# A change to a kernel

A Trainium2 kernel in raw Bass. Each change is traced through the code before it is run; then its result is given, and at the end why.

## The inputs

From the reference program:

~~~python
kernel_name = 'mk_gps_d1_gnn_r8_5b1157'
~~~

The reference program's inputs, by name, type and shape:

~~~text
x: float32 [1250, 768]
src: int32 [40000]
dst: int32 [40000]
edge_type_3: int32 [40000]
L0_gnn_W1: float32 [3, 768, 768]
L0_gnn_q1: float32 [768, 4]
L0_gnn_k1: float32 [768, 4]
L0_gnn_b1: float32 [768]
L0_gnn_W2: float32 [3, 768, 768]
L0_gnn_q2: float32 [768, 1]
L0_gnn_k2: float32 [768, 1]
L0_gnn_b2: float32 [768]
L0_mix_W_qkv: float32 [768, 2304]
L0_mix_b_qkv: float32 [2304]
L0_mix_W_out: float32 [768, 768]
L0_mix_b_out: float32 [768]
L0_ffn_weight_t: int8 [768, 768]
L0_ffn_bias: float32 [768]
~~~

## The kernel

This version passes the check below. Parts that the changes do not touch are left out, as marked.

~~~python
from contextlib import ExitStack
import concourse.bass as bass
from concourse import mybir
F32 = mybir.dt.float32
F16 = mybir.dt.float16
BF16 = mybir.dt.bfloat16
I32 = mybir.dt.int32
I8 = mybir.dt.int8
U16 = mybir.dt.uint16
ALU = mybir.AluOpType
ACT = mybir.ActivationFunctionType
AX = mybir.AxisListType
ds = bass.ds
P = 128
N = 1250
D = 768
E = 40000
R = 3
H = 4
HD = D // H
K6 = D // P
NB = -(-N // P)
NPAD = NB * P
TAIL = N - (NB - 1) * P
WD = 42
WK = WD * R
NW = -(-N // WD)
ND = NW * WD
DB = 3 * WD
NDB = ND // DB
DTAIL = N - (NDB - 1) * DB
ET = 125
NT = E // ET
NP = NT // 2
CW = 384
# ... lines 36 to 41 stand in the diff
BIG = -1e30
GW = 2 * DB
NG = ND // GW
M2_0 = 1
KEEP = 12800
WT_TILES = 2 * R * K6
PW = 25
OHS = 4
MAGIC = 12582912.0
def build(nc, x, src, dst, et, W1, q1, k1, b1, W2, q2, k2, b2, Wqkv, bqkv, Wo, bo, wf, bf, W1t, W2t, out):
    ctx = ExitStack()
    with ctx:
        def sem(name):
            return ctx.enter_context(nc.semaphore(name))
        base = 16512
        used = [base]
        def keep(name, shape, dt, size):
            n = size
            for s in shape[1:]:
                n *= s
            t = nc.alloc_sbuf_tensor_at(name, shape, dt, offset=used[0])
            used[0] += -(-n // 32) * 32
            return t
        def place(name, shape, dt, offset):
            return nc.alloc_sbuf_tensor_at(name, shape, dt, offset=base + KEEP + -(-offset // 32) * 32)
        ident = keep("ident", [P, P], F32, 4)
        ident16 = keep("ident16", [P, P], F16, 2)
        iota_s = keep("iota_s", [P, ND], F16, 2)
        iota_k = keep("iota_k", [P, WK], F16, 2)
        neg_w = keep("neg_w", [P, NW], F32, 4)
        kcol = keep("kcol", [P, NB, R * H], F32, 4)
        kcol_leak = keep("kcol_leak", [P, NB, R * H], F32, 4)
        mkt = keep("mkt", [P, H, NW], F32, 4)
        stat = keep("stat", [P, 2, 2, 6], F32, 4)
        mv = keep("mv", [P, 2, 2], F32, 4)
        rstd = keep("rstd", [P, 2, 1], F32, 4)
# ... lines 78 to 83 stand in the diff
        zm = keep("zm", [P, K6, 2 * K6], F32, 4)
        wqk_hi = keep("wqk_hi", [P, K6, 2 * R * H], F16, 2)
        wqk_lo = keep("wqk_lo", [P, K6, 2 * R * H], F16, 2)
        wqk2_hi = keep("wqk2_hi", [P, K6, 2 * R], F16, 2)
        wqk2_lo = keep("wqk2_lo", [P, K6, 2 * R], F16, 2)
        keyT = keep("keyT", [P, 2 * NT], F32, 4)
        srcT = keep("srcT", [P, 2 * NT], F32, 4)
        assert used[0] <= base + KEEP, used
        xt_hi = place("xt_hi", [P, K6, NPAD], F16, 0)
        xt_lo = place("xt_lo", [P, K6, NPAD], F16, 15360)
        wst = [place(f"wst{j}", [P, K6, CW], F32, 30720 + 9216 * j) for j in range(2)]
        w_hi = [place(f"w_hi{j}", [P, K6, CW], F16, 49152 + 4608 * j) for j in range(2)]
        w_lo = [place(f"w_lo{j}", [P, K6, CW], F16, 58368 + 4608 * j) for j in range(2)]
        X = place("X", [P, NB, D], F32, 67584)
        KF = place("KF", [P, NB, D], F32, 98304)
        V = place("V", [P, NB, K6, P + 1], F32, 129024)
        QF = place("QF", [P, K6, NPAD], F32, 159984)
        xn = [place(f"xn{j}", [P, D], F32, 159984 + 3072 * j) for j in range(2)]
        ev_t = [place(f"ev_t{j}", [P, CW], F32, 166400 + 1536 * j) for j in range(2)]
        ev_m = [place(f"ev_m{j}", [P, CW], F32, 169600 + 1536 * j) for j in range(2)]
        yt_hi = place("yt_hi", [P, K6, NPAD], F16, 98304)
        yt_lo = place("yt_lo", [P, K6, NPAD], F16, 98304 + 15360)
# ... lines 106 to 124 left out
        CT = place("CT", [P, NB, R, ND], U16, 124160)
# ... lines 126 to 159 left out
        he = place("he", [P, NDB, HD + 1], F32, 53760)
        he_z = place("he_z", [P, NDB, 1], F32, 123296)
        he_m = place("he_m", [P, NDB, HD], F32, 61536)
        he_e = place("he_e", [P, NDB, HD], F32, 115616)
        b1_bc = place("b1_bc", [P, D], F32, 69216)
        x2 = [place(f"x2_{r}", [P, NB, XR2], F16, (70784, 0, 30784)[r]) for r in range(R)]
        qb2 = [place(f"qb2_{j}", [P, 2, R, GW], F32, 101568 + 6048 * j) for j in range(2)]
        v2 = [place(f"v2_{j}", [P, GW], F32, 113664 + 1024 * j) for j in range(2)]
        p2 = [place(f"p2_{j}", [P, GW], F32, 115712 + 1024 * j) for j in range(2)]
        ph2 = [place(f"ph2_{j}", [P, GW + 4], F16, 117760 + 512 * j) for j in range(2)]
        pl2 = [place(f"pl2_{j}", [P, GW + 4], F16, 118784 + 512 * j) for j in range(2)]
        ot = [place(f"ot{j}", [P, D], F32, (67712, 119808)[j]) for j in range(2)]
        ac = [place(f"ac{j}", [P, D], F32, 61568 + 3072 * j) for j in range(2)]
        oz = [place(f"oz{j}", [P, 2], F32, 122880 + 32 * j) for j in range(2)]
# ... lines 174 to 178 left out
        al_2 = place("al_2", [32, R, 1, WD], F32, 117888)
        al2_2 = place("al2_2", [32, R, 1, WD], F32, 118400)
        mx_2 = place("mx_2", [32, 1, WD], F32, 118912)
# ... lines 182 to 195 stand in the diff
            return nc.dram_tensor(name, shape, dt, kind="Internal").ap()
        acc_d = scratch("acc_d", (NPAD, D), F32)
        xr_d = scratch("xr_d", (H, R, NB, P, 2 * HD), F16)
        x2_d = scratch("x2_d", (R, NB, P, 2 * D), F16)
# ... lines 200 to 202 left out
        tab_d = scratch("tab_d", (1, 4 * 32), I32)
        tq_d = scratch("tq_d", (2, R * H, ND), F32)
        tq2_d = scratch("tq2_d", (2, R, ND), F32)
        h_d = scratch("h_d", (ND, D), F32)
        y_d = scratch("y_d", (ND, D), F32)
        def sub(t, i):
            v = t[:, ds(i, 1)]
            if len(v.shape) == 2:
                return v
            names = "abcd"[:len(v.shape) - 2]
            return v.rearrange(f"p o {' '.join(names)} -> p (o {names[0]}) {' '.join(names[1:])}")
# ... lines 214 to 217 left out
        mv_done = sem("mv_done")
        vare_done = sem("vare_done")
        rstd_done = sem("rstd_done")
# ... lines 221 to 287 left out
        v_step = sem("v_step")
        x_done = sem("x_done")
        p_done = sem("p_done")
        phi_done = sem("phi_done")
        plo_done = sem("plo_done")
        mm_done = sem("mm_done")
# ... lines 294 to 307 left out
        q2b_in = [sem(f"q2b_in{j}") for j in range(2)]
        ac_in = [sem(f"ac_in{j}") for j in range(2)]
        o_step = sem("o_step")
# ... lines 311 to 324 stand in the diff
            out += [Wo[:, c * CW:(c + 1) * CW] for c in range(2)]
            out += [W1[r, :, c * CW:(c + 1) * CW] for r in range(R) for c in range(2)]
            return [w.rearrange("(k p) n -> p k n", p=P) for w in out]
# ... lines 328 to 373 left out
        def load_h(sp, hf):
            sp.dma_start(hn[hf][0:DB, :, :], h_d[:, hf * CW:(hf + 1) * CW].rearrange("(b p) n -> p b n", p=DB)).then_inc(hn_in[hf], 16)
        def store_x2(sp, m, i, j):
            r, hf = m // 2, m % 2
            sp.dma_start(x2_d[r, ds(i, 1), :, :].rearrange("o p (s n) -> p (o s) n", s=2)[:, :, hf * CW:(hf + 1) * CW],
                         ev2[j][:, :, :]).then_inc(ev_out[j], 16)
        def load_q2(sp, g):
            sp.dma_start(qb2[g % 2][:, :, :, :].rearrange("p s r d -> p (s r) d"),
                         tq2_d[:, :, g * GW:(g + 1) * GW].rearrange("s r d -> (s r) d").unsqueeze(0).to_broadcast([P, 2 * R, GW])
                         ).then_inc(q2b_in[g % 2], 16)
        def store_y(sp, g):
# ... lines 385 to 394 stand in the diff
            for a, arr in enumerate((src, dst, et)):
                rows = arr.rearrange("(t e) -> t e", e=ET)
                sp.dma_start(e_int[:, 0:2, a, :], rows[0:2 * P, :].rearrange("(c p) e -> p c e", p=P)).then_inc(e_in, 16)
                sp.dma_start(e_int[0:NT - 2 * P, 2, a, :], rows[2 * P:NT, :]).then_inc(e_in, 16)
            sp.wait_ge(consts_done, 1)
            sp.dma_start(X[:, 0:NB - 1, :], x[0:(NB - 1) * P, :].rearrange("(b p) d -> p b d", p=P)).then_inc(x_in, 16)
            sp.dma_start(X[0:TAIL, NB - 1, :], x[(NB - 1) * P:N, :]).then_inc(x_in, 16)
            sp.dma_start(bk_bc[:, :], bqkv[D:3 * D].unsqueeze(0).to_broadcast([P, 2 * D])).then_inc(bias_in, 16)
            sp.dma_start(bq_col[:, :], bqkv[0:D].rearrange("(k p) -> p k", p=P), allow_slow_non_contiguous=True).then_inc(bias_in, 16)
            sp.dma_start(bsum[:, :], bo.unsqueeze(0).to_broadcast([P, D])).then_inc(bias_in, 16)
            sp.dma_start(b2_bc0[:, :], b2.unsqueeze(0).to_broadcast([P, D])).then_inc(bias_in, 16)
# ... lines 406 to 440 left out
            for r in range(R):
                rows = kq_d[R * H + r * H:R * H + (r + 1) * H, 0:ND]
# ... lines 443 to 514 left out
            for m in range(2 * R):
                if 2 <= m + 2 < 2 * R:
                    weights_load2(m + 2)
                if m == M2_0 + 3:
                    for j in range(2):
                        sp.wait_ge(ev_out[j], 16 * (R * NB + m * NB // 2) + 16)
                    sp.dma_start(x2[0][:, :, 0:2 * D], x2_d[0].rearrange("b p n -> p b n")).then_inc(x2_in[0], 16)
                with sp.Fori(0, NB // 2) as ii:
                    if M2_0 <= m < M2_0 + 3:
                        for jw in range(2):
                            w = 2 * (NB // 2 * (m - M2_0) + ii) + jw
                            sp.wait_ge(mk2_step, 2 * w + 1)
                            sp.dma_start(mb2[jw][0:WK, :], mb_d[ds(w, 1), :, :].rearrange("o p n -> (o p) n")).then_inc(mb_in[jw], 16)
# ... lines 528 to 539 left out
            for r in range(1, R):
                sp.dma_start(x2[r][:, :, 0:2 * D], x2_d[r].rearrange("b p n -> p b n")).then_inc(x2_in[r], 16)
            for g in range(NG):
                if g >= 2:
                    sp.wait_ge(v_step, V2_0 + 2 * (g - 1) * R * NB)
                    load_q2(sp, g)
                if g >= 1:
                    sp.wait_ge(o_step, 8 * g)
                for b in range(2):
# ... lines 549 to 568 stand in the diff
            pool.memset(ident[:, :], 0.0)
# ... lines 570 to 576 stand in the diff
                               pattern=[[-1, P]], channel_multiplier=1).then_inc(consts_done, 1)
            pool.wait_ge(consts_done, 3)
            pool.tensor_copy(ident16[:, :], ident[:, :]).then_inc(consts_done, 1)
            pool.iota(wlo[:, :], [[WK - 1, 2]], base=0, channel_multiplier=WK, allow_small_or_imprecise_dtypes=True)
            pool.iota(tix[:, 0, :].rearrange("p (t u) -> p t u", u=2), [[1, NP], [0, 2]], base=1, channel_multiplier=0, allow_small_or_imprecise_dtypes=True)
            pool.iota(tix[:, 1, :].rearrange("p (t u) -> p t u", u=2), [[1, NP], [0, 2]], base=1000, channel_multiplier=0, allow_small_or_imprecise_dtypes=True)
            pool.affine_select(out=ltri[:, :], in_=ones[0:32, 0:32], compare_op=ALU.is_gt, fill=0.0, base=0,
                               pattern=[[1, 32]], channel_multiplier=-1).then_inc(e_const, 1)
            def w_lo_part(c):
                pool.wait_ge(w_hi_done, c + 1)
# ... lines 587 to 600 stand in the diff
            w_lo_part(3)
            pool.iota(iota_s[:, :], [[1, ND]], base=0, channel_multiplier=0, allow_small_or_imprecise_dtypes=True)
            pool.iota(iota_k[:, :], [[1, WK]], base=0, channel_multiplier=0, allow_small_or_imprecise_dtypes=True)
            pool.iota(neg_w[:, :], [[-WK, NW]], base=0, channel_multiplier=0, allow_small_or_imprecise_dtypes=True).then_inc(consts_done, 1)
            pool.wait_ge(bias_in, 64)
            pool.tensor_tensor(bsum[:, :], bsum[:, :], b2_bc0[:, :], ALU.add).then_inc(xb_done, 1)
# ... lines 607 to 609 left out
            with pool.Fori(0, NB) as i:
                pool.tensor_tensor(sub(X, i), sub(X, i), bsum[:, :], ALU.add).then_inc(xb_done, 1)
# ... lines 612 to 614 left out
            for n in range(K6 * NRG):
                g, p6 = n // K6, n % K6
                pool.wait_ge(y_hi, n + 1)
                pool.tensor_tensor(yt_lo[:, p6, g * RG:(g + 1) * RG], yv[n % 2][:, :], yt_hi[:, p6, g * RG:(g + 1) * RG],
                                   ALU.subtract).then_inc(y_lo, 1)
# ... lines 620 to 622 left out
            pool.memset(CT[:, NB - 1, :, :], 0).then_inc(ct_clear, 1)
# ... lines 624 to 630 left out
            for h in range(H):
                for r in range(R):
                    with pool.Fori(0, NB // 2) as ss:
                        for j in range(2):
                            n = (h * R + r) * NB + 2 * ss + j
                            pool.wait_ge(phi_done, n + 1)
                            pool.wait_ge(mm_done, n + 1)
                            pool.tensor_tensor(pl[j][:, 0:ND], pf[j][:, :], ph[j][:, 0:ND], ALU.subtract).then_inc(plo_done, 1)
            pool.wait_ge(mm_done, H * R * NB + 2)
# ... lines 640 to 645 left out
            pool.memset(x2[0][:, :, 2 * D:2 * D + 1], 1.0)
            for j in range(2):
                pool.memset(ph2[j][:, GW:GW + 4], 0.0)
                pool.memset(pl2[j][:, GW:GW + 4], 0.0).then_inc(one_done, 1)
            pool.wait_ge(g_done, 18 * NB)
            for r in range(1, R):
                pool.memset(x2[r][:, :, 2 * D:2 * D + 1], 1.0).then_inc(one_done, 1)
            for g in range(NG):
                for r in range(R):
                    with pool.Fori(0, NB // 2) as ss:
                        for j in range(2):
                            n = H * R * NB + (g * R + r) * NB + 2 * ss + j
# ... lines 658 to 671 stand in the diff
                act.wait_ge(w_in[c % 2], 16 * (c // 2 + 1))
                if c >= 2:
                    weights_free(act, c - 2)
                act.activation(w_hi[c % 2][:, :, :], wst[c % 2][:, :, :], ACT.Copy).then_inc(w_hi_done, 1)
            w_hi_part(0)
            w_hi_part(1)
            with act.Fori(0, NB // 2) as ii:
                for j in range(2):
                    for hf in range(2):
                        n = 2 * (2 * ii + j) + hf
                        act.wait_ge(tr_done, n + 1)
                        act.activation(xt_hi[:, 3 * hf:3 * hf + 3, ds((2 * ii + j) * P, P)],
                                       ps[:, 2 * j + hf, 0:3 * P].rearrange("p (k n) -> p k n", k=3), ACT.Copy).then_inc(th_done, 1)
            for c in range(2):
                with act.Fori(0, NB // 2) as ii:
                    for j in range(2):
# ... lines 688 to 692 left out
                        act.activation(ev_m[j][:, :], ev_m[j][:, :], ACT.Exp, scale=-1.0).then_inc(kv_e, 1)
# ... lines 694 to 740 left out
            for p0, p1, chunk in w1_segments():
                with act.Fori(p0, p1) as wi:
                    for jw in range(2):
# ... lines 744 to 752 left out
                        for g in range(3):
# ... lines 754 to 757 left out
                            else:
                                rows = ND - (NB - 1) * P
# ... lines 760 to 812 left out
            def ht_hi(hf):
                with act.Fori(0, NDB // 2) as ii:
                    for j in range(2):
                        n = hf * NDB + 2 * ii + j
                        act.wait_ge(tr_done, 2 * NB + n + 1)
                        act.activation(xt_hi[:, 3 * hf:3 * hf + 3, ds((2 * ii + j) * DB, DB)],
                                       ps[:, j, 0:3 * DB].rearrange("p (k n) -> p k n", k=3), ACT.Copy).then_inc(th_done, 1)
# ... lines 820 to 823 left out
            for g in range(NRG):
                act.wait_ge(kr_done, NRG + g + 1)
                act.activation(kq2[:, g * RG:(g + 1) * RG], ps[0:2 * R, g, 0:RG], ACT.Copy).then_inc(kr_out, 1)
            act.wait_ge(kc_free, 2)
            act.activation(kcol_leak[:, :, 0:R], kcol[:, :, 0:R], ACT.Copy, scale=0.2).then_inc(kl_done, 1)
            w_hi_part(C_2 + 1)
            for m in range(2 * R):
                with act.Fori(0, NB // 2) as ii:
                    for j in range(2):
                        n = (2 * R + m) * NB + 2 * ii + j
                        act.wait_ge(ev_out[j], 16 * ((2 * R + m) * NB // 2 + ii) + 16)
                        act.wait_ge(g_done, 6 * NB + n + 1)
# ... lines 836 to 857 stand in the diff
            dve.sem_inc(g_free, 2)
            dve.sem_inc(q_free, 4)
            dve.sem_inc(y_lo, 2)
# ... lines 861 to 869 left out
            dve.scalar_tensor_tensor(e_key[:, 0:2, :], e_flt[:, 0:2, 1, :], 3.0, e_flt[:, 0:2, 2, :], ALU.mult, ALU.add)
            dve.scalar_tensor_tensor(e_key[0:rest, 2, :], e_flt[0:rest, 2, 1, :], 3.0, e_flt[0:rest, 2, 2, :], ALU.mult, ALU.add).then_inc(e_step, 1)
            dve.wait_ge(e_step, 2)
            for c, rows in enumerate((P, P, rest)):
                for m, op in enumerate((ALU.min, ALU.max)):
                    last = dve.tensor_reduce(tmm[0:rows, c, m:m + 1], e_key[0:rows, c, :], AX.X, op)
            last.then_inc(e_step, 1)
            dve.wait_ge(e_step, 3)
            dve.wait_ge(consts_done, 2)
            for c, rows in enumerate((P, P, rest)):
                for m in range(2):
                    last = dve.tensor_scalar(tbc[0:rows, c, m, :], ones[0:rows, 0:32], tmm[0:rows, c, m:m + 1], None, ALU.mult)
            last.then_inc(e_step, 1)
# ... lines 883 to 891 left out
            dve.scalar_tensor_tensor(ovl[:, :], srow[:, 1, :], wlo[:, 0:1], wrk[:, :], ALU.is_ge, ALU.mult).then_inc(e_row, 1)
            dve.wait_ge(e_row, 3)
            dve.scalar_tensor_tensor(srow[:, 0, :], ovl[:, :], -1000.0, tix[:, 1, :], ALU.mult, ALU.add)
            dve.tensor_tensor(srow[:, 1, :], ovl[:, :], tix[:, 0, :], ALU.mult).then_inc(e_row, 1)
            dve.wait_ge(e_row, 4)
            dve.tensor_reduce(tab[:, 3:4], srow[:, 0, :], AX.X, ALU.min)
            dve.tensor_reduce(tab[:, 4:5], srow[:, 1, :], AX.X, ALU.max).then_inc(e_row, 1)
# ... lines 899 to 901 left out
            dve.tensor_tensor(tab[:, 5:6], tab[:, 4:5], tab[:, 0:1], ALU.subtract).then_inc(e_base, 1)
            dve.wait_ge(e_base, 2)
            dve.tensor_scalar(tab[:, 1:2], tab[:, 5:6], 2.0, None, ALU.max).then_inc(e_row, 1)
            dve.wait_ge(e_tr, 2)
            dve.tensor_copy(tab[:, 2:3], ps[0:32, 4, 0:1]).then_inc(e_base, 1)
            dve.wait_ge(e_base, 3)
# ... lines 908 to 919 stand in the diff
                                  ps[:, 2 * j + hf, 0:3 * P].rearrange("p (k n) -> p k n", k=3),
# ... lines 921 to 927 stand in the diff
                    dve.wait_ge(tl_done, 2 * i + 2)
                    dve.tensor_scalar(xn[j][:, :], sub(X, i), mv[:, j, 0:1], rstd[:, j, :], ALU.subtract, ALU.mult).then_inc(ln_done, 1)
                for j in range(2):
# ... lines 931 to 934 left out
            for c in range(2):
                with dve.Fori(0, NB // 2) as ii:
                    for j in range(2):
# ... lines 938 to 940 left out
                        dve.tensor_tensor(ev_t[j][:, :], ps[:, 6 + j, 0:CW], bk_bc[:, c * CW:(c + 1) * CW], ALU.add).then_inc(g_free, 1)
                    for j in range(2):
                        n = c * NB + 2 * ii + j
                        dve.wait_ge(kv_e, n + 1)
                        dve.scalar_tensor_tensor(sub(KF, 2 * ii + j)[:, c * CW:(c + 1) * CW], ev_t[j][:, :], 0.0, ev_m[j][:, :],
                                                 ALU.max, ALU.add).then_inc(kv_out, 1)
            for c in range(2):
                with dve.Fori(0, NB // 2) as ii:
                    for j in range(2):
# ... lines 950 to 952 left out
                        dve.tensor_tensor(sub(V, i)[:, 3 * c:3 * c + 3, 0:P], ps[:, 6 + j, 0:CW].rearrange("p (k n) -> p k n", k=3),
                                          bk_bc[:, D + c * CW:D + (c + 1) * CW].rearrange("p (k n) -> p k n", k=3), ALU.add).then_inc(g_free, 1)
# ... lines 955 to 960 left out
            for p6 in range(K6):
                o = p6 % 3 * (P + 1)
                for hf in range(2):
                    h0, h1 = 64 * hf, 64 * hf + 64
                    dve.tensor_copy(kvd[h0:h1, p6, h0:h1], ps[h0:h1, 4 + p6 // 3, o + h0:o + h1])
                    last = dve.tensor_copy(zm[h0:h1, p6, 2 * p6 + hf:2 * p6 + hf + 1], ps[h0:h1, 4 + p6 // 3, o + P:o + P + 1])
# ... lines 967 to 1100 left out
            def head_z(h):
                if h == 0:
                    dve.wait_ge(b1_in, 16)
                for q, (b0, b_end) in enumerate(PARTS):
# ... lines 1105 to 1111 left out
                    for b in range(b0, b_end):
                        last = dve.scalar_tensor_tensor(he_m[0:DB, b, :], he[0:DB, b, 0:HD], he_z[0:DB, b, :], b1_bc[0:DB, h * HD:(h + 1) * HD],
# ... lines 1114 to 1158 left out
            dve.tensor_copy(kcol[:, :, 0:R], ps[:, 4, 0:NB * 2 * R].rearrange("p (i n) -> p i n", i=NB)[:, :, R:2 * R]).then_inc(kc_free, 1)
            dve.sem_inc(mk2_step, 4)
            for m in range(2 * R):
                if m == M2_0:
                    dve.wait_ge(k2_in, 48)
                with dve.Fori(0, NB // 2) as ii:
                    for j in range(2):
                        dve.wait_ge(xr_hi, (2 * R + m) * NB + 2 * ii + j + 1)
                        dve.tensor_tensor(ev2[j][:, 0, :], ps[:, 6 + j, 0:CW], ev2[j][:, 1, :], ALU.subtract).then_inc(g_free, 1)
                    if M2_0 <= m < M2_0 + 3:
                        for jw in range(2):
# ... lines 1170 to 1173 left out
                            dve.tensor_tensor_reduce(out=tt_junk2[jw][0:WK, :], in0=mb2[jw][0:WK, :], in1=kbc2[0:WK, :], scale=1.0, scalar=2 * BIG,
                                                     op0=ALU.add, op1=ALU.max, accum_out=mk2[jw][0:WK, :]).then_inc(mk2_step, 1)
                            dve.wait_ge(mk2_step, 2 * w + 5)
                            dve.tensor_copy(mkt[0:WK, 0, ds(w, 1)], mk2[jw][0:WK, :]).then_inc(mk2_step, 1)
                if m == 2 * R - 2:
                    softmax_tables(14, 1, 2, q2_in, 16, mr2, qr2, al_2, al2_2, mx_2, mx2_2, tq2)
            def group_out(g):
                dve.wait_ge(mm_done, H * R * NB + (g + 1) * R * NB + 2)
                for b in range(2):
# ... lines 1183 to 1243 stand in the diff
            pe.wait_ge(e_step, 4)
            for c, rows in enumerate((P, P, NT - 2 * P)):
                o = slice(c * P, c * P + rows)
                pe.transpose(ps[0:ET, 4, o], e_key[0:rows, c, :], ident[0:rows, 0:rows])
                pe.transpose(ps[0:ET, 5, o], e_flt[0:rows, c, 0, :], ident[0:rows, 0:rows])
                for m in range(2):
                    last = pe.transpose(ps[0:32, 6 + m, o], tbc[0:rows, c, m, :], ident[0:rows, 0:rows])
            last.then_inc(e_tr, 1)
# ... lines 1252 to 1254 left out
            with pe.Fori(0, NB // 2) as ii:
                for j in range(2):
                    i = 2 * ii + j
                    pe.wait_ge(ln_done, i + 1)
                    for hf in range(2):
                        pe.wait_ge(tl_done, 2 * i + hf + 1)
                        for k in range(3):
                            last = pe.transpose(ps[:, 2 * j + hf, k * P:(k + 1) * P], xn[j][:, (3 * hf + k) * P:(3 * hf + k + 1) * P], ident[:, :])
                        last.then_inc(tr_done, 1)
            def product(c, t_hi, t_lo, i, bank):
                hi, lo = w_hi[c % 2], w_lo[c % 2]
                for k in range(K6):
# ... lines 1267 to 1269 left out
                    last = pe.matmul(ps[:, bank, 0:CW], a_lo, hi[:, k, :], start=False, stop=(k == K6 - 1))
# ... lines 1271 to 1281 left out
            for p6 in range(K6):
                o = p6 % 3 * (P + 1)
                for b in range(NB):
                    rows = P if b < NB - 1 else TAIL
                    last = pe.matmul(ps[:, 4 + p6 // 3, o:o + P + 1], KF[0:rows, b, p6 * P:(p6 + 1) * P], V[0:rows, b, p6, :],
# ... lines 1287 to 1289 left out
            def wq_tile(t):
                r, nb = t // K6 % R, t % K6
                pe.wait_ge(wt_in[t % 3], 16 * (t // 3 + 1))
                for k in range(K6):
# ... lines 1294 to 1299 left out
                    last = pe.matmul(o, wt[t % 3][:, k * P:(k + 1) * P], q, start=(t % (WT_TILES // 2) == 0 and k == 0), stop=(nb == K6 - 1),
                                     skip_group_check=True)
                last.then_inc(wt_used, 1)
            for c in range(2):
                cc = C_Q + c
                pe.wait_ge(w_lo_done, cc + 1)
                for fb in range(3):
                    for k in range(K6):
                        w_h, w_l = w_hi[cc % 2][:, k, fb * P:(fb + 1) * P], w_lo[cc % 2][:, k, fb * P:(fb + 1) * P]
                        for step, (w, t) in enumerate(((w_h, xt_hi), (w_h, xt_lo), (w_l, xt_hi))):
                            for g in range(NRG):
# ... lines 1311 to 1313 left out
                                last = pe.matmul(ps[:, g, 0:RG], w, t[:, k, g * RG:(g + 1) * RG], start=(k == 0 and step == 0),
# ... lines 1315 to 1325 left out
            for g in range(NRG):
                for p6 in range(K6):
                    last = pe.matmul(ps[0:2 * K6, g, 0:RG], zm[:, p6, :], QF[:, p6, g * RG:(g + 1) * RG], start=(p6 == 0), stop=(p6 == K6 - 1))
# ... lines 1329 to 1341 left out
            def node_columns(hi, lo, n):
                for i in range(NB):
                    o = ps[:, 4, i * n:(i + 1) * n]
                    for k in range(K6):
# ... lines 1346 to 1348 left out
                        last = pe.matmul(o, a_lo, hi[:, k, :], start=False, stop=(k == K6 - 1), skip_group_check=True)
                last.then_inc(kc_done, 1)
            def node_rows(hi, lo, n):
                for g in range(NRG):
                    for k in range(K6):
                        for step, (w, t) in enumerate(((hi, xt_hi), (hi, xt_lo), (lo, xt_hi))):
                            last = pe.matmul(ps[0:n, g, 0:RG], w[:, k, :], t[:, k, g * RG:(g + 1) * RG], start=(k == 0 and step == 0),
# ... lines 1356 to 1370 left out
            def count_window(w, count, first):
                def tile(jj, start, stop):
                    pe.wait_ge(oh_rdy, first + jj + 1)
                    for u in range(2):
                        slot = (first + jj) % (OHS // 2) * 2 + u
                        for q in range(3):
                            last = pe.matmul(ps[:, q, 0:ND // 3], oh_k[0:ET, ds(slot, 1), :].rearrange("p o n -> p (o n)"),
# ... lines 1378 to 1385 left out
            for p0, p1, chunk in w1_segments():
# ... lines 1387 to 1389 left out
                with pe.Fori(p0, p1) as wi:
                    _, count, first = window(pe, 2 * wi, False)
                    for jw in range(2):
# ... lines 1393 to 1401 left out
                        for g in range(3):
                            pe.wait_ge(ct_done, 3 * w + g + 1)
                            for i in range(4 * g, min(4 * g + 4, NB)):
                                n = min(P, ND - i * P)
                                last = pe.transpose(ps[0:n, 3 + g, (i - 4 * g) * WK:(i - 4 * g + 1) * WK], c_row[0:WK, i * P:i * P + n], ident[0:WK, 0:WK])
# ... lines 1407 to 1415 left out
            for h in range(H):
                last = pe.transpose(ps[0:NW, 0, h * WK:(h + 1) * WK], mkt[0:WK, h, :], ident[0:WK, 0:WK])
# ... lines 1418 to 1420 left out
            def unit_products(n, h, r, s, j, first):
                rows = xrh[h % 2][:, r, :, :]
# ... lines 1423 to 1431 left out
                for b in range(NDB):
                    mm = pe.matmul(out[b], pl[j][:, b * DB:b * DB + P], hi, start=False, stop=False, skip_group_check=True)
# ... lines 1434 to 1445 left out
            for hf in range(2):
                pe.wait_ge(hn_in[hf], 16)
                for b in range(NDB):
                    pe.wait_ge(tl_done, 2 * NB + hf * NDB + b + 3)
                    for k in range(3):
                        last = pe.transpose(ps[:, b % 2, k * DB:(k + 1) * DB], hn[hf][0:DB, b, k * P:(k + 1) * P], ident[0:DB, 0:DB])
# ... lines 1452 to 1469 left out
            def unit_products2(g, r, s, j, first):
                rows = x2[r]
                def cols(a, b):
                    return rows[:, ds(s, 1), a:b].rearrange("p o n -> p (o n)")
                for b in range(2):
                    bank = 4 * (g % 2) + 2 * b
                    p_hi, p_lo = ph2[j][:, b * DB:b * DB + P], pl2[j][:, b * DB:b * DB + P]
                    for p, off, n1 in ((p_hi, D, 1), (p_hi, 0, 0), (p_lo, D, 1)):
                        start = first and p is p_hi and n1 == 1
                        pe.matmul(ps[:, bank, 0:CW], p, cols(off, off + CW), start=start, stop=False, skip_group_check=True)
                        mm = pe.matmul(ps[:, bank + 1, 0:CW + n1], p, cols(off + CW, off + D + n1), start=start, stop=False, skip_group_check=True)
                mm.then_inc(mm_done, 1)
            for g in range(NG):
                if g >= 2:
                    pe.wait_ge(o_step, 8 * (g - 1))
                if g == 1:
                    pe.wait_ge(g_free, 18 * NB + 2)
                for r in range(R):
# ... lines 1488 to 1492 left out
                    for s in range(2 if r == 0 else 0):
                        pe.wait_ge(plo_done, n0 + s + 3)
                        unit_products2(g, r, s, s, s == 0)
                    with pe.Fori(1 if r == 0 else 0, NB // 2) as ss:
                        for j in range(2):
# ... lines 1498 to 1504 stand in the diff
                if b >= 2:
# ... lines 1506 to 1520 stand in the diff
            ffn_product(NDB - 1)
_INS = ["x", "src", "dst", "edge_type_3", "L0_gnn_W1", "L0_gnn_q1", "L0_gnn_k1", "L0_gnn_b1", "L0_gnn_W2", "L0_gnn_q2",
        "L0_gnn_k2", "L0_gnn_b2", "L0_mix_W_qkv", "L0_mix_b_qkv", "L0_mix_W_out", "L0_mix_b_out", "L0_ffn_weight_t",
# ... lines 1524 to 1546 left out
~~~

## The check

Each version is built for the chip and then run in the instruction-level simulator with its race detector on. The run must end, and the outputs must be finite and agree with the reference within bounds. A version can fail by a data race, a semaphore race, a deadlock, NaN or inf, wrong values, a read of memory that it has not written, or a refusal by the build. The simulator fills memory that was never written with NaN and refuses most reads of bytes that still belong to an earlier tile.

## Change 1, to the kernel above

~~~diff
--- before.py
+++ after.py
@@ -36,6 +36,7 @@
 XH = 2 * HD + 2
 XR2 = 2 * D + 2
 V2_0 = 3 * H * R * NB // 2
+U2 = H * R * NB
 PARTS = ((0, 6), (6, NDB))
 NRG = 4
 RG = NPAD // NRG
@@ -78,6 +79,8 @@
         bq_col = keep("bq_col", [P, K6], F32, 4)
         cst = keep("cst", [P, 4], F32, 4)
         vare = keep("vare", [P, 2, 1], F32, 4)
+        fmv = keep("fmv", [P, NDB, 2], F32, 4)
+        frstd = keep("frstd", [P, NDB, 1], F32, 4)
         tick = keep("tick", [P, 2], F32, 4)
         ones = keep("ones", [P, P], F32, 4)
         tabrow = keep("tabrow", [1, 4 * 32], I32, 4)
@@ -182,14 +185,13 @@
         mx2_2 = place("mx2_2", [32, 1, WD], F32, 119104)
         tq2 = place("tq2", [32, 2, R, WD], F32, 119296)
         mk2 = [place(f"mk2_{j}", [P, 1], F32, 120320 + 32 * j) for j in range(2)]
-        wf8 = place("wf8", [P, K6, D // 4], I32, 0)
-        wf16 = place("wf16", [P, K6, D], F16, 4608)
-        bf_bc = place("bf_bc", [P, D], F32, 13824)
-        fx = [place(f"fx{j}", [P, D], F32, 16896 + 3072 * j) for j in range(2)]
-        fn = [place(f"fn{j}", [P, D], F32, 23040 + 3072 * j) for j in range(2)]
-        fq = [place(f"fq{j}", [P, D], F16, 29184 + 1536 * j) for j in range(2)]
-        fqt = [place(f"fqt{j}", [P, K6, P], F16, 32256 + 1536 * j) for j in range(2)]
-        fo = [place(f"fo{j}", [P, D], F32, 35328 + 3072 * j) for j in range(2)]
+        fx = place("fx", [P, NDB, D], F32, 70784)
+        wf16 = place("wf16", [P, K6, D], F16, 0)
+        bf_bc = place("bf_bc", [P, D], F32, 9216)
+        fn = [place(f"fn{j}", [P, D], F32, 12288 + 3072 * j) for j in range(2)]
+        fq = [place(f"fq{b}", [P, D], F16, 18432 + 1536 * b + 64 * (b >= NDB - 2)) for b in range(NDB)]
+        wf8 = place("wf8", [P, K6, D // 4], I32, 26112)
+        fqt = [place(f"fqt{j}", [P, K6, P], F16, 33856 + 1536 * j) for j in range(2)]
         ps = ctx.enter_context(nc.psum_tensor("ps", [P, 8, 512], F32))
         ps16 = ps[:, :, :].bitcast(F16)
         def scratch(name, shape, dt):
@@ -311,14 +313,15 @@
         ot_out = [sem(f"ot_out{j}") for j in range(2)]
         wf_in = sem("wf_in")
         wf_done = sem("wf_done")
-        fx_in = [sem(f"fx_in{j}") for j in range(2)]
+        fx_in = sem("fx_in")
         f_step = sem("f_step")
+        fq_done = sem("fq_done")
         f_tr = sem("f_tr")
         f_cp = sem("f_cp")
         f_mm = sem("f_mm")
+        fb_done = sem("fb_done")
         f_out = sem("f_out")
-        fo_done = sem("fo_done")
-        fo_st = [sem(f"fo_st{j}") for j in range(2)]
+        fo_st = sem("fo_st")
         def chunks():
             out = [Wqkv[:, D + c * CW:D + (c + 1) * CW] for c in range(4)]
             out += [Wqkv[:, c * CW:(c + 1) * CW] for c in range(2)]
@@ -385,10 +388,14 @@
             for b in range(2):
                 sp.wait_ge(o_step, 8 * g + 4 * b + 4)
                 sp.dma_start(y_d[(2 * g + b) * DB:(2 * g + b + 1) * DB, :], ot[b][0:DB, :]).then_inc(ot_out[b], 16)
+        def stats_of(ss):
+            return range(3 * (ss - 2), min(3 * (ss - 1), NDB - 2)) if ss >= 2 else range(0)
+        def quantised_in(ss):
+            return range(2 * (ss - 1), 2 * ss) if ss >= 1 else range(0)
         def store_out(sp, b):
             rows = DB if b < NDB - 1 else DTAIL
-            sp.wait_ge(fo_done, b + 1)
-            sp.dma_start(out[b * DB:b * DB + rows, :], fo[b % 2][0:rows, :]).then_inc(fo_st[b % 2], 16)
+            sp.wait_ge(f_out, 2 * b + 2)
+            sp.dma_start(out[b * DB:b * DB + rows, :], fx[0:rows, b, :]).then_inc(fo_st, 16)
         block = ctx.enter_context(nc.Block())
         @block.sync
         def _(sp):
@@ -549,20 +556,16 @@
                     sp.dma_start(ac[b][0:DB, :], acc_d[(2 * g + b) * DB:(2 * g + b + 1) * DB, :]).then_inc(ac_in[b], 16)
                 if g >= 1:
                     store_y(sp, g - 1)
-            store_y(sp, NG - 1)
             for b in range(2):
-                sp.wait_ge(ot_out[b], 16 * NG)
+                sp.wait_ge(ot_out[b], 16 * (NG - 1))
+            sp.wait_ge(mm_done, U2 + ((NG - 1) * R + 1) * NB + 2)
+            sp.dma_start(fx[0:DB, 0:NDB - 2, :], y_d.rearrange("(b p) n -> p b n", p=DB)[:, 0:NDB - 2, :]).then_inc(fx_in, 16)
+            sp.wait_ge(mm_done, U2 + ((NG - 1) * R + 2) * NB + 2)
             sp.dma_start(wf8[:, :, :], wf.rearrange("(k p) n -> p k n", p=P)).then_inc(wf_in, 16)
             sp.dma_start(bf_bc[:, :], bf.unsqueeze(0).to_broadcast([P, D])).then_inc(wf_in, 16)
             for b in range(NDB):
-                if b >= 2:
-                    sp.wait_ge(fo_done, b - 1)
-                sp.dma_start(fx[b % 2][0:DB, :], y_d[b * DB:(b + 1) * DB, :]).then_inc(fx_in[b % 2], 16)
-                if b >= 1:
-                    store_out(sp, b - 1)
-            store_out(sp, NDB - 1)
-            for j in range(2):
-                sp.wait_ge(fo_st[j], 16 * NDB // 2)
+                store_out(sp, b)
+            sp.wait_ge(fo_st, 16 * NDB)
         @block.gpsimd
         def _(pool):
             pool.memset(X[:, NB - 1, :], 0.0).then_inc(consts_done, 1)
@@ -570,7 +573,7 @@
             pool.memset(ones[:, :], 1.0)
             pool.memset(cst[:, 0:1], 1e-5)
             pool.memset(cst[:, 1:2], -0.5)
-            pool.memset(cst[:, 2:3], 0.02)
+            pool.memset(cst[:, 2:3], -MAGIC)
             pool.memset(V[:, :, :, P:P + 1].rearrange("p b k o -> p (b k) o"), 1.0).then_inc(consts_done, 1)
             pool.wait_ge(consts_done, 2)
             pool.affine_select(out=ident[:, :], in_=ident[:, :], compare_op=ALU.not_equal, fill=1.0, base=0,
@@ -587,14 +590,14 @@
                 if c >= 2:
                     weights_free(pool, c - 2)
                 pool.tensor_tensor(w_lo[c % 2][:, :, :], wst[c % 2][:, :, :], w_hi[c % 2][:, :, :], ALU.subtract).then_inc(w_lo_done, 1)
-            def rstd_part(j, n):
+            def rstd_part(j, n, mean_var, out, rows=P):
                 pool.wait_ge(mv_done, n + 1)
-                pool.tensor_tensor(vare[:, j, :], mv[:, j, 1:2], cst[:, 0:1], ALU.add).then_inc(vare_done, 1)
+                pool.tensor_tensor(vare[0:rows, j, :], mean_var[0:rows, 1:2], cst[0:rows, 0:1], ALU.add).then_inc(vare_done, 1)
                 pool.wait_ge(vare_done, n + 1)
-                pool.tensor_tensor(rstd[:, j, :], vare[:, j, :], cst[:, 1:2], ALU.pow).then_inc(rstd_done, 1)
+                pool.tensor_tensor(out[0:rows, :], vare[0:rows, j, :], cst[0:rows, 1:2], ALU.pow).then_inc(rstd_done, 1)
             with pool.Fori(0, NB // 2) as ii:
                 for j in range(2):
-                    rstd_part(j, 2 * ii + j)
+                    rstd_part(j, 2 * ii + j, mv[:, j, :], rstd[:, j, :])
             w_lo_part(0)
             w_lo_part(1)
             w_lo_part(2)
@@ -658,14 +661,15 @@
                             pool.wait_ge(phi_done, n + 1)
                             pool.wait_ge(mm_done, n + 1)
                             pool.tensor_tensor(pl2[j][:, 0:GW], p2[j][:, :], ph2[j][:, 0:GW], ALU.subtract).then_inc(plo_done, 1)
-            def add_x(b):
-                pool.wait_ge(f_out, 2 * b + 2)
-                pool.tensor_tensor(fo[b % 2][0:DB, :], fo[b % 2][0:DB, :], fx[b % 2][0:DB, :], ALU.add).then_inc(fo_done, 1)
+                    if g == NG - 1 and r == 1:
+                        for b in range(NDB - 2):
+                            rstd_part(b % 2, NB + b, fmv[:, b, :], frstd[:, b, :], DB)
+            for b in range(NDB - 2, NDB):
+                rstd_part(b % 2, NB + b, fmv[:, b, :], frstd[:, b, :], DB)
+            pool.wait_ge(wf_in, 32)
             for b in range(NDB):
-                rstd_part(b % 2, NB + b)
-                if b >= 1:
-                    add_x(b - 1)
-            add_x(NDB - 1)
+                pool.wait_ge(f_step, 3 * b + 1)
+                pool.tensor_tensor(fx[0:DB, b, :], fx[0:DB, b, :], bf_bc[0:DB, :], ALU.add).then_inc(fb_done, 1)
         @block.scalar
         def _(act):
             def w_hi_part(c):
@@ -836,22 +840,41 @@
                         act.activation(ev2[j][:, 1, :], ps[:, 6 + j, 0:CW], ACT.Copy).then_inc(xr_hi, 1)
                 if m + 2 < 2 * R:
                     w_hi_part(C_2 + m + 2)
+            def exponentials2(g, r, ss):
+                n = U2 + (g * R + r) * NB + 2 * ss
+                for j in range(2):
+                    act.wait_ge(v_step, V2_0 + 2 * (n - U2 + j) + 2)
+                    act.activation(v2[j][:, :], v2[j][:, :], ACT.Exp).then_inc(x_done, 1)
+                for j in range(2):
+                    act.wait_ge(p_done, n + j + 3)
+                    act.wait_ge(mm_done, n + j + 1)
+                    act.activation(ph2[j][:, 0:GW], p2[j][:, :], ACT.Copy).then_inc(phi_done, 1)
+            def quantised(b):
+                act.wait_ge(f_step, 3 * b + 3)
+                act.activation(fq[b][0:DB, :], fn[b % 2][0:DB, :], ACT.Identity, bias=cst[0:DB, 2:3]).then_inc(fq_done, 1)
             for g in range(NG):
                 for r in range(R):
-                    with act.Fori(0, NB // 2) as ss:
-                        n = H * R * NB + (g * R + r) * NB + 2 * ss
-                        for j in range(2):
-                            act.wait_ge(v_step, V2_0 + 2 * (n - H * R * NB + j) + 2)
-                            act.activation(v2[j][:, :], v2[j][:, :], ACT.Exp).then_inc(x_done, 1)
-                        for j in range(2):
-                            act.wait_ge(p_done, n + j + 3)
-                            act.wait_ge(mm_done, n + j + 1)
-                            act.activation(ph2[j][:, 0:GW], p2[j][:, :], ACT.Copy).then_inc(phi_done, 1)
-            act.wait_ge(wf_in, 32)
-            act.activation(wf16[:, :, :], wf8[:, :, :].bitcast(I8), ACT.Copy).then_inc(wf_done, 1)
+                    if g < NG - 1 or r < 2:
+                        with act.Fori(0, NB // 2) as ss:
+                            exponentials2(g, r, ss)
+                    else:
+                        for ss in range(NB // 2):
+                            exponentials2(g, r, ss)
+                            if ss == 1:
+                                act.wait_ge(wf_in, 32)
+                                act.activation(wf16[:, :, :], wf8[:, :, :].bitcast(I8), ACT.Copy).then_inc(wf_done, 1)
+                                act.wait_ge(wf_done, 1)
+                            for b in quantised_in(ss):
+                                quantised(b)
+            def transposed(b):
+                act.wait_ge(f_tr, b + 1)
+                if b >= 2:
+                    act.wait_ge(f_mm, b - 1)
+                act.activation(fqt[b % 2][:, :, 0:DB], ps16[:, b % 2, 0:K6 * DB].rearrange("p (k n) -> p k n", k=K6), ACT.Copy).then_inc(f_cp, 1)
             for b in range(NDB):
-                act.wait_ge(f_tr, b + 1)
-                act.activation(fqt[b % 2][:, :, 0:DB], ps16[:, b % 2, 0:K6 * DB].rearrange("p (k n) -> p k n", k=K6), ACT.Copy).then_inc(f_cp, 1)
+                transposed(b)
+                if b == 2 or b == 4:
+                    quantised(NDB - 2 + (b - 2) // 2)
         @block.vector
         def _(dve):
             dve.sem_inc(tl_done, 4)
@@ -908,12 +931,12 @@
             dve.wait_ge(e_row, 6)
             dve.tensor_copy(tabi[:, :], tab[:, 0:4]).then_inc(e_row, 1)
             dve.wait_ge(x_in, 32)
-            def row_stats(src, j, n, rows=P):
+            def row_stats(src, j, n, mean_var, rows=P):
                 for hf in range(2):
                     dve.bn_stats(stat[0:rows, j, hf, :], src[0:rows, hf * CW:(hf + 1) * CW]).then_inc(st_done, 1)
                 dve.wait_ge(st_done, 2 * n + 2)
                 dve.memset(tick[:, j:j + 1], 0.0)
-                dve.bn_aggr(mv[0:rows, j, :], stat[0:rows, j, :, :].rearrange("p a b -> p (a b)")).then_inc(mv_done, 1)
+                dve.bn_aggr(mean_var[0:rows, :], stat[0:rows, j, :, :].rearrange("p a b -> p (a b)")).then_inc(mv_done, 1)
             def lo_half(i, j, hf):
                 dve.wait_ge(th_done, 2 * i + hf + 1)
                 dve.tensor_tensor(xt_lo[:, 3 * hf:3 * hf + 3, ds(i * P, P)],
@@ -921,7 +944,7 @@
                                   xt_hi[:, 3 * hf:3 * hf + 3, ds(i * P, P)], ALU.subtract).then_inc(tl_done, 1)
             with dve.Fori(0, NB // 2) as ii:
                 for j in range(2):
-                    row_stats(sub(X, 2 * ii + j), j, 2 * ii + j)
+                    row_stats(sub(X, 2 * ii + j), j, 2 * ii + j, mv[:, j, :])
                 for j in range(2):
                     i = 2 * ii + j
                     dve.wait_ge(rstd_done, i + 1)
@@ -1183,61 +1206,78 @@
                     k = 8 * g + 4 * b
                     bank = 4 * (g % 2) + 2 * b
                     dve.wait_ge(ac_in[b], 16 * (g + 1))
-                    if g >= 1:
+                    if 1 <= g < NG - 1:
                         dve.wait_ge(ot_out[b], 16 * g)
+                    y = ot[b] if g < NG - 1 else fx[:, NDB - 2 + b, :]
                     dve.tensor_scalar(oz[b][0:DB, 0:1], ps[0:DB, bank + 1, CW:CW + 1], 1e-30, None, ALU.max).then_inc(o_step, 1)
                     dve.wait_ge(o_step, k + 1)
                     dve.reciprocal(oz[b][0:DB, 1:2], oz[b][0:DB, 0:1]).then_inc(o_step, 1)
                     dve.wait_ge(o_step, k + 2)
                     for hf in range(2):
-                        dve.scalar_tensor_tensor(ot[b][0:DB, hf * CW:(hf + 1) * CW], ps[0:DB, bank + hf, 0:CW], oz[b][0:DB, 1:2],
+                        dve.scalar_tensor_tensor(y[0:DB, hf * CW:(hf + 1) * CW], ps[0:DB, bank + hf, 0:CW], oz[b][0:DB, 1:2],
                                                  ac[b][0:DB, hf * CW:(hf + 1) * CW], ALU.mult, ALU.add).then_inc(o_step, 1)
+            def weights_part(g, r, ss):
+                n = U2 + (g * R + r) * NB + 2 * ss
+                for j in range(2):
+                    s = 2 * ss + j
+                    dve.wait_ge(p_done, n + j + 1)
+                    dve.tensor_scalar(v2[j][:, :], qb2[g % 2][:, 1, r, :], sub(kcol_leak, s)[:, r:r + 1], None, ALU.add).then_inc(v_step, 1)
+                    dve.wait_ge(v_step, V2_0 + 2 * (n - U2 + j) + 1)
+                    dve.scalar_tensor_tensor(v2[j][:, :], qb2[g % 2][:, 0, r, :], sub(kcol, s)[:, r:r + 1], v2[j][:, :],
+                                             ALU.add, ALU.max).then_inc(v_step, 1)
+                for j in range(2):
+                    dve.wait_ge(x_done, n + j + 1)
+                    dve.wait_ge(plo_done, n + j + 1)
+                    dve.scalar_tensor_tensor(p2[j][:, :], v2[j][:, :], 2.0,
+                                             CT[:, ds(2 * ss + j, 1), r, g * GW:(g + 1) * GW].rearrange("p o n -> p (o n)"),
+                                             ALU.min, ALU.mult).then_inc(p_done, 1)
+            def quantise(b):
+                j = b % 2
+                dve.wait_ge(rstd_done, NB + b + 1)
+                if b >= 2:
+                    dve.wait_ge(fq_done, b - 1)
+                dve.tensor_scalar(fn[j][0:DB, :], fx[0:DB, b, :], fmv[0:DB, b, 0:1], frstd[0:DB, b, :], ALU.subtract, ALU.mult).then_inc(f_step, 1)
+                dve.wait_ge(f_step, 3 * b + 1)
+                dve.tensor_scalar(fn[j][0:DB, :], fn[j][0:DB, :], 50.0, MAGIC, ALU.mult, ALU.add).then_inc(f_step, 1)
+                dve.wait_ge(f_step, 3 * b + 2)
+                dve.tensor_scalar(fn[j][0:DB, :], fn[j][0:DB, :], MAGIC + 127.0, MAGIC - 128.0, ALU.min, ALU.max).then_inc(f_step, 1)
             for g in range(NG):
                 dve.wait_ge(q2b_in[g % 2], 16 * (g // 2 + 1))
                 for r in range(R):
-                    with dve.Fori(0, NB // 2) as ss:
-                        n = H * R * NB + (g * R + r) * NB + 2 * ss
-                        for j in range(2):
-                            s = 2 * ss + j
-                            dve.wait_ge(p_done, n + j + 1)
-                            dve.tensor_scalar(v2[j][:, :], qb2[g % 2][:, 1, r, :], sub(kcol_leak, s)[:, r:r + 1], None, ALU.add).then_inc(v_step, 1)
-                            dve.wait_ge(v_step, V2_0 + 2 * (n - H * R * NB + j) + 1)
-                            dve.scalar_tensor_tensor(v2[j][:, :], qb2[g % 2][:, 0, r, :], sub(kcol, s)[:, r:r + 1], v2[j][:, :],
-                                                     ALU.add, ALU.max).then_inc(v_step, 1)
-                        for j in range(2):
-                            dve.wait_ge(x_done, n + j + 1)
-                            dve.wait_ge(plo_done, n + j + 1)
-                            dve.scalar_tensor_tensor(p2[j][:, :], v2[j][:, :], 2.0,
-                                                     CT[:, ds(2 * ss + j, 1), r, g * GW:(g + 1) * GW].rearrange("p o n -> p (o n)"),
-                                                     ALU.min, ALU.mult).then_inc(p_done, 1)
+                    if g < NG - 1 or r == 0:
+                        with dve.Fori(0, NB // 2) as ss:
+                            weights_part(g, r, ss)
+                    else:
+                        for ss in range(NB // 2):
+                            weights_part(g, r, ss)
+                            for b in stats_of(ss) if r == 1 else quantised_in(ss):
+                                if r == 1:
+                                    if b == 0:
+                                        dve.wait_ge(fx_in, 16)
+                                    row_stats(fx[:, b, :], b % 2, NB + b, fmv[:, b, :], DB)
+                                else:
+                                    if b == 0:
+                                        dve.wait_ge(mm_done, U2 + ((NG - 1) * R + 2) * NB + 2)
+                                    quantise(b)
                     if r == 0 and g >= 1:
                         group_out(g - 1)
             group_out(NG - 1)
+            dve.wait_ge(o_step, 8 * NG)
+            for b in range(NDB - 2, NDB):
+                row_stats(fx[:, b, :], b % 2, NB + b, fmv[:, b, :], DB)
             def block_out(b):
-                j = b % 2
+                dve.wait_ge(fb_done, b + 1)
                 dve.wait_ge(f_mm, b + 1)
-                if b >= 2:
-                    dve.wait_ge(fo_st[j], 16 * (b // 2))
                 for hf in range(2):
-                    dve.scalar_tensor_tensor(fo[j][0:DB, hf * CW:(hf + 1) * CW], ps[0:DB, 2 + 2 * j + hf, 0:CW], 0.02 * 0.01,
-                                             bf_bc[0:DB, hf * CW:(hf + 1) * CW], ALU.mult, ALU.add).then_inc(f_out, 1)
-            for b in range(NDB):
-                j = b % 2
-                dve.wait_ge(fx_in[j], 16 * (b // 2 + 1))
-                row_stats(fx[j][:, :], j, NB + b, DB)
-                dve.wait_ge(rstd_done, NB + b + 1)
-                if b >= 2:
-                    dve.wait_ge(f_tr, b - 1)
-                dve.tensor_scalar(fn[j][0:DB, :], fx[j][0:DB, :], mv[0:DB, j, 0:1], rstd[0:DB, j, :], ALU.subtract, ALU.mult).then_inc(f_step, 1)
-                dve.wait_ge(f_step, 4 * b + 1)
-                dve.tensor_scalar(fn[j][0:DB, :], fn[j][0:DB, :], 50.0, MAGIC, ALU.mult, ALU.add).then_inc(f_step, 1)
-                dve.wait_ge(f_step, 4 * b + 2)
-                dve.tensor_scalar(fn[j][0:DB, :], fn[j][0:DB, :], -MAGIC, 127.0, ALU.add, ALU.min).then_inc(f_step, 1)
-                dve.wait_ge(f_step, 4 * b + 3)
-                dve.tensor_scalar(fq[j][0:DB, :], fn[j][0:DB, :], -128.0, None, ALU.max).then_inc(f_step, 1)
-                if b >= 1:
-                    block_out(b - 1)
-            block_out(NDB - 1)
+                    cols = slice(hf * CW, (hf + 1) * CW)
+                    dve.scalar_tensor_tensor(fx[0:DB, b, cols], ps[0:DB, 4 + 2 * (b % 2) + hf, 0:CW], 0.02 * 0.01, fx[0:DB, b, cols],
+                                             ALU.mult, ALU.add).then_inc(f_out, 1)
+            block_out(0)
+            quantise(NDB - 2)
+            block_out(1)
+            quantise(NDB - 1)
+            for b in range(2, NDB):
+                block_out(b)
         @block.tensor
         def _(pe):
             pe.wait_ge(consts_done, 4)
@@ -1498,7 +1538,7 @@
                             pe.wait_ge(plo_done, n0 + 2 * ss + j + 3)
                             unit_products2(g, r, 2 * ss + j, j, False)
             pe.wait_ge(wf_done, 1)
-            pe.wait_ge(o_step, 8 * NG)
+            pe.wait_ge(o_step, 8 * NG - 8)
             def ffn_product(b):
                 j = b % 2
                 pe.wait_ge(f_cp, b + 1)
@@ -1506,15 +1546,16 @@
                     pe.wait_ge(f_out, 2 * (b - 1))
                 for hf in range(2):
                     for k in range(K6):
-                        mm = pe.matmul(ps[0:DB, 2 + 2 * j + hf, 0:CW], fqt[j][:, k, 0:DB], wf16[:, k, hf * CW:(hf + 1) * CW],
+                        mm = pe.matmul(ps[0:DB, 4 + 2 * j + hf, 0:CW], fqt[j][:, k, 0:DB], wf16[:, k, hf * CW:(hf + 1) * CW],
                                        start=(k == 0), stop=(k == K6 - 1))
                 mm.then_inc(f_mm, 1)
+            pe.wait_ge(o_step, 8 * NG)
             for b in range(NDB):
-                pe.wait_ge(f_step, 4 * b + 4)
+                pe.wait_ge(fq_done, b + 1)
                 if b >= 2:
                     pe.wait_ge(f_cp, b - 1)
                 for k in range(K6):
-                    last = pe.transpose(ps16[:, b % 2, k * DB:(k + 1) * DB], fq[b % 2][0:DB, k * P:(k + 1) * P], ident16[0:DB, 0:DB])
+                    last = pe.transpose(ps16[:, b % 2, k * DB:(k + 1) * DB], fq[b][0:DB, k * P:(k + 1) * P], ident16[0:DB, 0:DB])
                 last.then_inc(f_tr, 1)
                 if b >= 1:
                     ffn_product(b - 1)
~~~

### Trace

1. Hunks in diff order.
- U2 = 120. New keeps fmv and frstd.
- Tail buffers: fx becomes one [P,10,768] tile at 70784. wf16, bf_bc, fn, ten fq, wf8 and fqt move. fo goes.
- Semaphores: fx_in and fo_st become single, fq_done and fb_done are new, fo_done goes.
- SP: group 4 is not stored to y_d; blocks 0-7 load in one DMA; outputs leave from fx.
- Pool: cst column 2 becomes -MAGIC; rstd_part takes operands; the bias add goes into fx.
- ACT: `quantised` and the wf16 copy move into g=4, r=2; `transposed` gains an f_mm wait.
- DVE: stats in g=4 r=1, quantise in r=2, group_out(4) writes fx, block_out works in place.
- PE: ffn banks 2-5 become 4-7; waits on fq_done.

2. Does the keep area still fit 12800? Running sum: ident 512, ident16 768, iota_s 3296, iota_k 3552, neg_w 3680, kcol 4160, kcol_leak 4640, mkt 5120, stat 5216, mv 5248, rstd 5280, bq_col 5312, cst 5344, vare 5376, fmv (80 to 96) 5472, frstd (40 to 64) 5536, tick 5568, ones 6080, tabrow 6592, zm 6880, wqk 7456, wqk2 7648, keyT 10208, srcT 12768. The assert holds with 32 bytes left. Semaphores fall by one.

3. Overlaps. x2[0] is 70784-101544, x2[1] is 0-30760, x2[2] is 30784-61544. fx ends at 101504, inside x2[0]. wf16 0-9216, bf_bc to 12288, fn to 18432, fq0-7 to 30720 and wf8 26112-30720 lie in x2[1]. fq8, fq9 (30784-33856) and fqt (to 36928) lie in x2[2]. wf8 shares bytes with fq5, fq6 and fq7; this needs an order.

4. Is x2[0] free when fx loads? mm_done runs two ahead (unit n gives n+3), so the last r=0 unit of g=4, n=249, gives 252. SP waits `U2 + ((NG - 1) * R + 1) * NB + 2` = 252. The Trainium skill states that matmuls complete in program order, so all earlier reads are over. The y_d rows come from groups 0-3; both `ot_out[b]` waits at 64 cover every one of those stores in full. Blocks 8 and 9 are no longer read from y_d.

5. x2[1]: SP waits 262, the end of r=1, before wf8 and bf_bc. ACT writes wf16 after wf_in 32, hence after 262. DVE writes fn first in quantise(0), after its own wait for 262. ACT's fq0 follows f_step 3, after that. fq5-7 follow `act.wait_ge(wf_done, 1)`, so wf8 has been consumed. fq8 comes after transposed(2), hence after f_tr 3, and fqt after f_tr 1; PE issues those transposes behind every r=2 unit. Ordered.

6. Can the interleaving lock up? stats_of gives 0-2, 3-5, 6-7 for ss=2, 3, 4. quantised_in gives 0-1, 2-3, 4-5, 6-7 for ss=1 to 4. DVE waits fx_in in r=1 ss=2; SP needs o_step 32 (group_out(3), already issued on DVE before r=1) and mm_done 252, which depends only on r=0 weights. Pool does rstd for 0-7 after its r=1 units; those units need only ACT and DVE weights of r=1, and DVE reaches stats 7 without needing any r=2 unit. In r=2, ss=0 weights need plo_done n+j+1, which the two-ahead count satisfies from r=1. quantise(0) at ss=1 needs rstd_done 11, met by Pool. quantise(2) at ss=2 needs fq_done 1, which ACT gives at ss=1 after exponentials2(1) and the wf16 copy, the latter needing only mm_done 262. No cycle here.

7. The tail order. DVE: group_out(4), stats 8 and 9, block_out(0), quantise(8), block_out(1), quantise(9), block_out(2..9). Pool: rstd 8 and 9, then the bias adds. ACT: transposed(0..2), quantised(8), transposed(3), (4), quantised(9), and the rest. block_out(0) needs fb_done 1 (f_step 1, long met) and f_mm 1 (PE at b=1 after f_cp 1). quantise(8) needs fq_done 7, given in the r=2 loop. transposed(4) needs f_tr 5 and f_mm 3; ffn_product(2) needs f_out 2 from block_out(0). quantise(9) needs block_out(1), so f_mm 2 and fb_done 2. PE at b=8 needs fq_done 9, and at b=9 needs 10; both chains above supply them. Pool at b=8 waits f_step 25 from quantise(8), not from a later block_out. It drains.

8. Counts. f_step is three per block in ascending order: 3b+1, 3b+2, 3b+3 match. st_done, mv_done, vare_done and rstd_done keep the index NB+b, also ascending. fq_done ascends 0-9. fo_st is waited only at 160, the total of all ten stores, and wf_in only at 32, so no partial DMA count is trusted.

9. Does reusing stat[j] over three consecutive stats race? For b=2, bn_stats follows bn_aggr(0) on DVE, with bn_stats(1) and its st_done wait between. The skill calls the VectorE queue strict FIFO, and that wait covers an instruction behind bn_aggr(0). fmv and frstd are per block, so a late quantise reads nothing overwritten, and rstd_done stands between bn_aggr and its reader.

10. fx in place: Pool's add waits f_step 3b+1, which is the end of the last unbiased read (stats are earlier). block_out waits fb_done b+1. SP's store waits f_out 2b+2. For blocks 8 and 9, group_out waits mm_done for the whole group, then `dve.wait_ge(o_step, 8 * NG)` precedes the stats.

11. PSUM: group 4 uses banks 0-3, group 3 banks 4-7. Transposes into banks 0 and 1 follow o_step 40. ffn banks 4+2j+hf agree in PE and block_out. ffn_product(b) waits f_out 2(b-1), so block_out(b-2) has left its bank pair; transposes wait f_cp b-1. fqt reuse has the new wait f_mm b-1, so ffn_product(b-2) is over. No bank is shared by two engines at once.

12. Values: after adding MAGIC, fn is an integer near 1.5·2^23; clamping to MAGIC+127 and MAGIC-128 is exact, and the skill gives ACTIVATE as one fp32 fused multiply-add with bias, so adding -MAGIC is exact and fits fp16. The bias operand is a legal [126,1] pointer. The output remains fx + bf + 0.0002·product. Whether a left-out line still reads cst column 2 as 0.02 cannot be seen; the old tail used the immediate 0.02 * 0.01.

13. Weighing: no fault found. The riskiest new access is ACT's fq5-7 over wf8, closed by `act.wait_ge(wf_done, 1)`; next is the fx load over x2[0], closed by the wait for 252. The remaining doubt is the 32-byte margin, which holds by sum, and unseen uses of cst. The forecast is that the version passes.

Verdict before the run: it passes the check (chance of passing: 88 in 100).

### Result

The version passed the check.

## Why change 1 passed

A near version read memory that it had not written, or went out of bounds:

~~~text
RuntimeError: Attempt to read data for sbuf tensor fmv_63 (id: 20) accessed memory that's partially uninitialized
~~~

From that version to this one (the hunks that bear on the fault; 3 others are left out):

~~~diff
--- before.py
+++ after.py
@@ -587,9 +591,9 @@
                     weights_free(pool, c - 2)
                 pool.tensor_tensor(w_lo[c % 2][:, :, :], wst[c % 2][:, :, :], w_hi[c % 2][:, :, :], ALU.subtract).then_inc(w_lo_done, 1)
-            def rstd_part(j, n, mean_var, out):
+            def rstd_part(j, n, mean_var, out, rows=P):
                 pool.wait_ge(mv_done, n + 1)
-                pool.tensor_tensor(vare[:, j, :], mean_var[:, 1:2], cst[:, 0:1], ALU.add).then_inc(vare_done, 1)
+                pool.tensor_tensor(vare[0:rows, j, :], mean_var[0:rows, 1:2], cst[0:rows, 0:1], ALU.add).then_inc(vare_done, 1)
                 pool.wait_ge(vare_done, n + 1)
-                pool.tensor_tensor(out, vare[:, j, :], cst[:, 1:2], ALU.pow).then_inc(rstd_done, 1)
+                pool.tensor_tensor(out[0:rows, :], vare[0:rows, j, :], cst[0:rows, 1:2], ALU.pow).then_inc(rstd_done, 1)
             with pool.Fori(0, NB // 2) as ii:
                 for j in range(2):
@@ -660,7 +664,7 @@
                     if g == NG - 1 and r == 1:
                         for b in range(NDB - 2):
-                            rstd_part(b % 2, NB + b, fmv[:, b, :], frstd[:, b, :])
+                            rstd_part(b % 2, NB + b, fmv[:, b, :], frstd[:, b, :], DB)
             for b in range(NDB - 2, NDB):
-                rstd_part(b % 2, NB + b, fmv[:, b, :], frstd[:, b, :])
+                rstd_part(b % 2, NB + b, fmv[:, b, :], frstd[:, b, :], DB)
             pool.wait_ge(wf_in, 32)
             for b in range(NDB):
~~~

The easiest place to break was the partition extent of the moved statistics. `row_stats(fx[:, b, :], b % 2, NB + b, fmv[:, b, :], DB)` writes `mean_var[0:rows, :]`, and DB is 126, so partitions 126 and 127 of the new `fmv` are written by no printed line. The near version's Pool line read `mean_var[:, 1:2]`, all 128 partitions. Its message names `fmv_63` as "partially uninitialized", which fits those two rows, though it prints no row numbers.

In this version `rstd_part` takes `rows`, reads `mean_var[0:rows, 1:2]`, writes `vare[0:rows, j, :]` and `out[0:rows, :]`, and both tail calls pass `DB`. Writer, reader and `quantise`, which uses `fmv[0:DB, b, 0:1]` and `frstd[0:DB, b, :]`, then agree on 126 rows.

The earlier kernel also read all of `mv[:, j, 1:2]` in its tail, after writing only 126 rows there. It was protected because `mv` was shared with the first layer norm, whose default `rows=P` had already filled all 128 partitions. Moving to a fresh `fmv` removed that cover.

The deciding rule comes from the check's statement and the message: a `tensor_tensor` whose input covers never-written bytes is refused. The near version's rows 126 and 127 would reach no output, so harm on a chip is unlikely; not run.

The trace in hindsight. The pass was forecast without testing the row extent of `fmv`. Step 9 came nearest but said of `fmv` that a "late quantise reads nothing overwritten", and did not ask whether Pool reads beyond the 126 written rows. Steps 4, 5 and 11 closed the buffer and bank reuse soundly.

Step 6 is false in "those units need only ACT and DVE weights of r=1": `pool.wait_ge(mm_done, n + 1)` also needs PE. It is false too in "depends only on r=0 weights": before group 4 PE also waits `pe.wait_ge(o_step, 8 * (g - 1))`, which `group_out(2)` supplies. Neither makes a cycle.

The recount of step 2 gives 12768 of 12800, as stated. Step 12 left open unseen readers of `cst` column 2; the pass shows no harm from one in the simulator.

To carry over. When statistics move from a shared tile to a new one, compare the partition range each writer fills with the range each reader takes. Here the old full-height read was covered only by an earlier phase's writes to `mv`.
